# A change to a kernel

A Trainium2 kernel in raw Bass. Each change is traced through the code before it is run; then its result is given, and at the end why.

## The inputs

From the reference program:

~~~python
kernel_name = 'mk_adaln_d1_jaxref_r4_91c680'
~~~

The reference program's inputs, by name, type and shape:

~~~text
L0_attn_x: float32 [16, 512, 256]
L0_attn_Wq: float32 [512, 256]
L0_attn_Wkv_down: float32 [64, 256]
L0_attn_Wk_up: float32 [512, 64]
L0_attn_Wv_up: float32 [512, 64]
L0_attn_Wo: float32 [256, 512]
L0_ffn_Wr: float32 [256, 8]
L0_ffn_br: float32 [8]
L0_ffn_W1: float32 [8, 256, 1024]
L0_ffn_b1: float32 [8, 1024]
L0_ffn_W2: float32 [8, 1024, 256]
L0_ffn_b2: float32 [8, 256]
L0_ffn_gamma: float32 [256]
L0_ffn_beta: float32 [256]
L0_ffn_token_mask: int32 [4, 512]
L0_c: float32 [16, 256]
L0_wmod: float32 [256, 1536]
~~~

## The kernel

This version passes the check below. Parts that the changes do not touch are left out, as marked.

~~~python
from contextlib import ExitStack
import concourse.bass as bass
from concourse import mybir
F32, F32R = mybir.dt.float32, mybir.dt.float32r
U32, I32 = mybir.dt.uint32, mybir.dt.int32
ALU, ACT, AX = mybir.AluOpType, mybir.ActivationFunctionType, mybir.AxisListType
P = 128
NB, T, D = 16, 512, 256
H, R = 8, 64
KC = D // P
TC = T // P
NT = NB * T
NCH = NT // P
E, F = 8, 1024
# ... lines 15 to 19 left out
class Stream:
    def __init__(self, sem, per, step, base):
        self.sem, self.per, self.step, self.base = sem, per, step, base
    def done(self, ins):
        ins.then_inc(self.sem, self.step)
    def wait(self, eng, b, k):
        value = b * (self.per * self.step) + (k + 1) * self.step + self.base
        if not isinstance(value, int) or value > self.base:
            eng.wait_ge(self.sem, value)
def start(eng, streams):
    for stream in streams:
        if stream.base:
            eng.sem_inc(stream.sem, stream.base)
def snap(eng, x):
    return x if isinstance(x, int) else eng.snap(x)
class PairStream:
    def __init__(self, sem, parity):
        self.sem, self.parity = sem, parity
    def done(self, ins):
        ins.then_inc(self.sem, 16)
    def wait(self, eng, b):
        eng.wait_ge(self.sem, b * 8 + (16 - 8 * self.parity))
class Chain:
    def __init__(self, eng, sem):
        self.eng, self.sem, self.n = eng, sem, 0
    def __call__(self, ins):
        ins.then_inc(self.sem, 1)
        self.n += 1
        self.eng.wait_ge(self.sem, self.n)
def hi_lo_matmul(eng, out, lhs, rhs, first=True, last=True):
    eng.matmul(out, lhs[0], rhs[0], start=first, stop=False)
    eng.matmul(out, lhs[0], rhs[1], start=False, stop=False)
    return eng.matmul(out, lhs[1], rhs[0], start=False, stop=last)
# ... lines 53 to 63 left out
def build_program(nc, ap, out):
    top = ExitStack()
    with top:
        def sb(name, shape, dt=F32, ctx=top):
            return ctx.enter_context(nc.sbuf_tensor(name, shape, dt))
        def sem(name, ctx=top):
            return ctx.enter_context(nc.semaphore(name))
        PS = top.enter_context(nc.psum_tensor("PS", [P, 8, 512], F32))
        h2_dram = nc.dram_tensor("h2_rows", [NT + P, D], F32).ap()
        acc_dram = nc.dram_tensor("acc_rows", [NT + P, D], F32).ap()
        mod_dram = nc.dram_tensor("mod_rows", [NB, 5, D], F32).ap()
        ktab_dram = nc.dram_tensor("key_rows", [NT + P, E], F32).ap()
        m = dict(ktab_dram=ktab_dram, PS=PS, h2_dram=h2_dram, acc_dram=acc_dram, mod_dram=mod_dram)
        m["X1"] = sb("X1", [P, NCH, D])
        m["IDENT"] = sb("IDENT", [P, P])
        m["LOGITS"] = sb("LOGITS", [P, NCH, E])
        with ExitStack() as attn:
            def sba(name, shape, dt=F32):
                return sb(name, shape, dt, attn)
            for k, shape, dt in (
                    ("AH", [P, KC, H * R], F32R), ("AL", [P, KC, H * R], F32R),
                    ("DH", [P, KC, 2 * R], F32R), ("DL", [P, KC, 2 * R], F32R),
                    ("GH", [P, H // 2, D], F32R), ("GL", [P, H // 2, D], F32R),
                    ("EPSC", [P, TC], F32), ("HALF", [P, TC], F32), ("ONE5", [P, TC], F32), ("NEG1", [P, TC], F32),
                    ("WR", [P, KC, E], F32), ("BR", [P, E], F32),
                    ("SA", [P, KC, NB], F32), ("CA1", [P, KC, NB], F32),
                    ("K2", [P, 2, T], F32R), ("Q2", [P, H, T], F32R),
                    ("V1", [P, 2, TC, 2 * R], F32)):
                m[k] = sba(k, shape, dt)
            m["s_xin"] = [PairStream(sem(f"xin{j}"), j) for j in range(2)]
# ... lines 94 to 100 stand in the diff
        with ExitStack() as tiles:
            last_norm(nc, out, m, sem, lambda name, shape, dt=F32: sb(name, shape, dt, tiles))
def setup(nc, ap, m, sem):
    PS, IDENT = m["PS"], m["IDENT"]
    with ExitStack() as ctx:
        def sb(name, shape, dt=F32):
            return ctx.enter_context(nc.sbuf_tensor(name, shape, dt))
        C = sb("C", [NB, D]); SG = sb("SG", [NB, D]); ST = sb("STc", [P, KC, NB])
        WM = sb("WM", [P, KC, 6 * D])
        WQ = sb("WQ", [R, H, D]); WK = sb("WK", [R, H, R]); WV = sb("WV", [R, H, R])
        WO = sb("WO", [P, KC, H * R]); WOT = sb("WOT", [R, H, D]); WD = sb("WD", [R, D])
        GB = sb("GBs", [NB, 2, D])
        MR = sb("MR", [NB, 5, D])
        MA = sb("MA", [NB, 2, D]); ZERO = sb("ZERO", [P, D])
        s_in, s_w, s_id, s_const, s_out = (sem(x) for x in ("s_in", "s_w", "s_id", "s_const", "s_setout"))
        s_pe, s_act, s_dve, s_mr = (sem(x) for x in ("s_setpe", "s_setact", "s_setdve", "s_mr"))
# ... lines 117 to 121 left out
        with nc.Block() as block:
            @block.sync
            def _(sp):
                sp.dma_start(C[:, :], ap["L0_c"]).then_inc(s_in, 16)
                sp.dma_start(WM[:, :, :], ap["L0_wmod"].rearrange("(k p) n -> p k n", p=P)).then_inc(s_in, 16)
                for j, name in enumerate(("L0_ffn_gamma", "L0_ffn_beta")):
                    sp.dma_start(GB[:, j, :], ap[name].partition_broadcast(NB)).then_inc(s_in, 16)
# ... lines 129 to 134 left out
                sp.dma_start(m["BR"][:, :], ap["L0_ffn_br"].partition_broadcast(P)).then_inc(s_w, 16)
# ... lines 136 to 141 left out
                sp.dma_start(m["h2_dram"][NT:NT + P, :], ZERO[:, :]).then_inc(s_out, 16)
                sp.dma_start(m["acc_dram"][NT:NT + P, :], ZERO[:, :]).then_inc(s_out, 16)
# ... lines 144 to 146 left out
            def _(pool):
                pool.memset(IDENT[:, :], 0.0).then_inc(s_id, 1)
                pool.wait_ge(s_id, 1)
                pool.affine_select(out=IDENT[:, :], in_=IDENT[:, :], compare_op=ALU.not_equal, fill=1.0, base=0,
                                   pattern=[[-1, P]], channel_multiplier=1).then_inc(s_id, 1)
# ... lines 152 to 162 left out
            def _(act):
# ... lines 164 to 166 left out
                for j in range(2):
                    act.activation(m["DH"][:, :, j * R:(j + 1) * R], wdt_ps, ACT.Copy).then_inc(s_act, 1)
                act.wait_ge(s_pe, PE_A)
                for k in range(KC):
                    act.activation(m["AH"][:, k, :], PS[:, 3 + k, :], ACT.Copy, scale=float(R) ** -0.5).then_inc(s_act, 1)
                act.wait_ge(s_pe, PE_WOT)
                for j in range(4):
                    act.activation(WOT[:, 2 * j:2 * j + 2, :], PS[0:R, 4 + j, :].rearrange("p (h n) -> p h n", h=2),
                                   ACT.Copy).then_inc(s_act, 1)
                for j in range(4):
                    act.wait_ge(s_pe, PE_G + j)
                    for odd in range(2):
                        act.activation(m["GH"][odd * R:(odd + 1) * R, j, :], PS[0:R, j, odd * D:(odd + 1) * D],
                                       ACT.Copy).then_inc(s_act, 1)
# ... lines 181 to 223 left out
            def _(dve):
# ... lines 225 to 248 left out
                dve.tensor_tensor(MR[:, 4, :], MR[:, 4, :], GB[:, 0, :], ALU.mult).then_inc(s_mr, 1)
# ... lines 250 to 254 left out
def attention(nc, ap, m, sem, sb):
    PS, IDENT, X1, LOGITS = m["PS"], m["IDENT"], m["X1"], m["LOGITS"]
# ... lines 257 to 277 left out
    def S(name, per, step=1, base=1):
        streams.append(Stream(sem(name), per, step, base))
        return streams[-1]
# ... lines 281 to 286 left out
    s_y, s_x1, s_lgc = S("y", TC), S("x1", TC), S("lgc", 1)
# ... lines 288 to 293 left out
    s_modin = [PairStream(sem(f"modin{j}"), j) for j in range(2)]
# ... lines 295 to 308 left out
    ORDER = [j for n in range(UNITS) for j in JOBS.get(n, [])]
# ... lines 310 to 315 left out
    FREED = {"mrow": (s_mrow, 1), "proj": (s_y, 1), "q": (s_qlo, 2), "n1t": (s_nf, 1), "lat": (s_klo, 1),
# ... lines 317 to 323 left out
    def wait_job_bank(eng, b, job):
        at = ORDER.index(job) - 1
        while True:
            kind, idx, off = ORDER[at % len(ORDER)]
# ... lines 328 to 330 left out
            if banks[kind, idx, off] == banks[job] and exists(bb):
                stream, each = FREED[kind]
                stream.wait(eng, bb, idx * each + each - 1)
# ... lines 334 to 337 left out
    def batches(eng, body, looped=NB - 4):
        only = bass.OrderedEngineSet([eng.engine])
# ... lines 340 to 346 left out
    with nc.Block() as block:
        @block.sync
        def _(sp):
            def load_x(b, par, row):
                sp.dma_start(X1[:, bass.ds(row, TC), :], x_rows[:, bass.ds(row, TC), :]
                             ).then_inc(s_xin[par].sem, 16)
            def body(b, par):
                if not (isinstance(b, int) and b == -2) and exists(b + 3):
                    row = snap(sp, (b + 3) * TC)
                    s_stat[0].wait(sp, b + 1, 2 * TC - 1)
                    load_x(b + 3, 1 - par, row)
                for n in range(UNITS):
# ... lines 359 to 364 left out
                    if n == 31 and exists(b):
                        row = snap(sp, b + 0)
                        s_gbb.wait(sp, b - 1, TC - 1)
                        sp.dma_start(MODB[:, :, :], m["mod_dram"][bass.ds(row, 1), 0:4, :].rearrange("a j n -> (a j) n").partition_broadcast(P)
                                     ).then_inc(s_modin[par].sem, 16)
            batches(sp, body)
        @block.gpsimd
        def _(pool):
            start(pool, streams)
            def norm_scale(which, nb):
# ... lines 375 to 377 left out
                s_stat[which].wait(pool, nb, 2 * TC - 1)
                st.done(pool.tensor_tensor(v, var, EPSC[:, :], ALU.add))
                st.wait(pool, nb, 0)
                (s_xn1, s_xn2)[which].wait(pool, nb - 1, TC - 1)
                st.done(pool.tensor_tensor(y, v, HALF[:, :], ALU.pow))
                st.wait(pool, nb, 1)
                st.done(pool.tensor_tensor(t, y, y, ALU.mult))
                st.wait(pool, nb, 2)
                st.done(pool.tensor_tensor(t, t, v, ALU.mult))
                st.wait(pool, nb, 3)
                st.done(pool.tensor_tensor(t, t, HALF[:, :], ALU.mult))
                st.wait(pool, nb, 4)
                st.done(pool.tensor_tensor(t, t, ONE5[:, :], ALU.add))
                st.wait(pool, nb, 5)
                st.done(pool.tensor_tensor(y, y, t, ALU.mult))
                st.wait(pool, nb, 6)
                st.done(pool.tensor_tensor(t, mean, y, ALU.mult))
                st.wait(pool, nb, 7)
# ... lines 396 to 431 left out
        def _(act):
            def body(b, par):
                for n in range(UNITS):
# ... lines 435 to 439 left out
                    for job in JOBS.get(n, []):
                        kind, idx, off = job
# ... lines 442 to 483 left out
                    if n == 30 and exists(b - 1):
                        row = snap(act, (b - 1) * T)
                        s_hadd.wait(act, b - 1, TC - 1)
                        for dram in (m["h2_dram"], m["acc_dram"]):
                            rows = dram[bass.ds(row, T), :].rearrange("(c p) n -> p c n", p=P)
# ... lines 489 to 511 left out
        def _(dve):
            def gate(which, c):
                dve.memset(GATE[:, which * 8 + c:which * 8 + c + 1], 0.0)
            def norm_stats(which, nb, c):
                w, st = norm[which], s_stat[which]
                if c == 0:
                    s_norm[which].wait(dve, nb - 1, NORM_OPS - 1)
                gate(which, c)
                st.done(dve.bn_stats(w["s6"][:, c, :], X1[:, bass.ds(nb * TC + c, 1), :].rearrange("p c n -> p (c n)")))
                if c == TC - 1:
                    st.wait(dve, nb, c)
# ... lines 523 to 547 left out
            def body(b, par):
                pb, pp, nb = b - 1, 1 - par, b + 2
                for n in range(UNITS):
                    normalise(b, n, 0)
                    for job in [x for x in ORDER if (at_slot(x) + LAG[x[0]]) % UNITS == n]:
                        kind, idx, off = job
# ... lines 554 to 564 left out
                        elif kind == "proj":
# ... lines 566 to 569 left out
                            s_y.wait(dve, jb, idx)
# ... lines 571 to 594 left out
                    if n in (18, 20, 22, 24) and exists(nb):
                        if n == 18:
                            s_xin[par].wait(dve, nb)
# ... lines 598 to 600 left out
        def _(pe):
            def body(b, par):
                for n in range(UNITS):
# ... lines 604 to 621 left out
                    for job in JOBS.get(n, []):
                        kind, idx, off = job
# ... lines 624 to 632 left out
                        elif kind == "q":
                            s_nhi.wait(pe, jb, KC - 1)
                            s_nlo.wait(pe, jb, KC - 1)
                            cols = slice(2 * idx * R, 2 * (idx + 1) * R)
# ... lines 637 to 657 left out
                        elif kind == "proj":
                            s_xhi.wait(pe, jb, 3)
                            s_xlo.wait(pe, jb, 3)
                            rows = slice(idx * P, (idx + 1) * P)
                            for p in range(H // 2):
                                last = hi_lo_matmul(pe, bank[:, 0:D], (XH[:, p, rows], XL[:, p, rows]),
                                                    (GH[:, p, :], GL[:, p, :]), p == 0, p == H // 2 - 1)
                            s_proj.done(last)
                        elif kind == "h2t":
                            s_hadd.wait(pe, jb, idx)
                            for k in range(KC):
                                last = pe.transpose(bank[:, k * P:(k + 1) * P], H2[:, idx, k * P:(k + 1) * P], IDENT[:, :])
                            s_h2t.done(last)
                        elif kind == "lg":
                            s_h2c.wait(pe, jb, TC - 1)
                            for c in range(TC):
                                for k in range(KC):
                                    last = pe.matmul(bank[:, c * E:(c + 1) * E], H2T[:, c, k, :], WR[:, k, :],
                                                     start=(k == 0), stop=(k == KC - 1))
                            s_lg.done(last)
                    tb, u = unit(b, n - 1)
                    if exists(tb):
                        h, c, vp = u // TC, u % TC, (par + (n - 1) // UNITS) % 2
                        if c == 0:
                            s_x.wait(pe, tb, 4 * (h - 2) + 3)
                            s_v.wait(pe, tb, 0)
# ... lines 684 to 689 stand in the diff
    BIG = 127 * P
    SLOTC = E * CAP // P
    NDIG = 15
    RING = 8
    STEPS = 2 * NCH // RING
    EQ, OH1, OH2, L2 = (sb(x, [P, NCH, E]) for x in ("EQ", "OH1", "OH2", "L2"))
    KEY = sb("KEY", [P, TC, NS, E])
    M1, M2, I1, I2, EX, W1, W2, DEN = (sb(x, [P, NCH]) for x in ("M1", "M2", "I1", "I2", "EX", "W1", "W2", "DENr"))
    RANK8 = sb("RANK8", [P, E])
    KT, JUNK, GT, EQT, SEL, SCAN, DST, ZT = (sb(x, [P, T]) for x in ("KT", "JUNK", "GT", "EQT", "SEL", "SCAN", "DST", "ZT"))
    DIFF, DIFM = sb("DIFF", [P, P], I32), sb("DIFM", [P, P], I32)
    SAME, LOWER, ONES = sb("SAME", [P, P]), sb("LOWER", [P, P]), sb("ONES", [P, P])
    DIGU, DIGF = sb("DIGU", [P, NDIG + 1, 4], U32), sb("DIGF", [P, NDIG])
    CAND, CNTS = sb("CAND", [P, 2, 4], U32), sb("CNTS", [P, 4])
    PASS, DIG = sb("PASS", [P, 3]), sb("DIG", [P, 1], U32)
    CNT = sb("CNT", [P, 8])
    ECOLI, ECOL = sb("ECOLI", [P, 1], I32), sb("ECOL", [P, 1])
    D1, D12 = sb("D1", [P, NCH]), sb("D12", [P, 2, NCH])
    DI, AI, BI = (sb(x, [P, 2 * NCH], U32) for x in ("DI", "AI", "BI"))
    AF, BF = sb("AF", [P, 2 * NCH]), sb("BF", [P, 2 * NCH])
    TOK1, IOT = sb("TOK1", [P, 2, NCH]), sb("IOT", [P, P])
    OB, OE, OA = sb("OB", [P, 2, RING, P]), sb("OE", [P, 2, RING, SLOTC]), sb("OA", [P, 2, RING, SLOTC])
# ... lines 712 to 722 stand in the diff
    dt_ps = PS[:, 4, :]
    list_ps, nb_ps = PS[:, 5, 0:SLOTC], PS[:, 6, 0:E]
    def by_expert(x):
        return x.unsqueeze(2).broadcast_to([P, NCH, E])
    with nc.Block() as block:
        @block.gpsimd
        def _(pool):
            n = [0]
            def link(ins):
                ins.then_inc(s_pool, 1)
                n[0] += 1
                pool.wait_ge(s_pool, n[0])
            link(pool.iota(RANK8[:, :], pattern=[[-1, E]], base=E, channel_multiplier=0, allow_small_or_imprecise_dtypes=True))
            link(pool.iota(DIFF[:, :], pattern=[[1, P]], base=P, channel_multiplier=-1))
            link(pool.iota(ECOLI[:, :], pattern=[[0, 1]], base=0, channel_multiplier=1))
            link(pool.iota(IOT[:, :], pattern=[[1, P]], base=0, channel_multiplier=0, allow_small_or_imprecise_dtypes=True))
            link(pool.iota(SPARE[:, :], pattern=[[0, 1]], base=NT + 1, channel_multiplier=1, allow_small_or_imprecise_dtypes=True))
            for j in range(2):
                link(pool.iota(TOK1[:, j, :].rearrange("p (a b) -> p a b", a=TC), pattern=[[P, TC], [TC * P, NS]], base=1,
                               channel_multiplier=1, allow_small_or_imprecise_dtypes=True))
# ... lines 743 to 752 left out
            with pool.Fori(0, STEPS // 2) as i:
                for par in range(2):
                    j = i * 2 + par
                    pool.wait_ge(s_oe, j + 1)
                    pool.tensor_tensor(OA[:, par, :, :], OE[:, par, :, :],
                                       tok[:, bass.ds(j * RING, RING)].unsqueeze(2).broadcast_to([P, RING, SLOTC]),
                                       ALU.mult).then_inc(s_oa, 1)
        @block.scalar
        def _(act):
            act.wait_ge(s_dd, 1)
            act.activation(EX[:, :], DEN[:, :], ACT.Exp).then_inc(s_exp, 1)
            act.wait_ge(s_kt, 1)
# ... lines 765 to 776 stand in the diff
            pe.wait_ge(s_key, TC)
            for q in range(TC):
                last = pe.transpose(kt_ps[:, q * P:(q + 1) * P], KEY[:, q, :, :].rearrange("p c e -> p (c e)"), IDENT[:, :])
            last.then_inc(s_kt, 1)
            pe.wait_ge(s_dve, MASKS_DONE)
            with pe.Fori(0, NDIG) as i:
                pe.wait_ge(s_cnt, i * 3 + 3)
                pe.matmul(cnt_ps, SAME[:, :], CNTS[:, 1:4], start=True, stop=True).then_inc(s_sum, 1)
            pe.wait_ge(s_tot, 1)
# ... lines 786 to 791 left out
            for q in range(TC):
                last = pe.transpose(dt_ps[:, q * P:(q + 1) * P], DST[:, q * P:(q + 1) * P], IDENT[:, :])
            last.then_inc(s_dt, 1)
            pe.matmul(nb_ps, ONES[:, :], NBD[:, :], start=True, stop=True).then_inc(s_nb, 1)
# ... lines 796 to 807 left out
        def _(dve):
            n = [0]
            def link(ins):
                ins.then_inc(s_dve, 1)
                n[0] += 1
                dve.wait_ge(s_dve, n[0])
# ... lines 814 to 828 left out
            dve.sem_inc(s_dd, 1)
# ... lines 830 to 841 left out
            for q in range(TC):
                dve.scalar_tensor_tensor(out=KEY[:, q, :, :], in0=EQ[:, q::TC, :], scalar=-1.0, in1=OH1[:, q::TC, :],
                                         op0=ALU.add, op1=ALU.add).then_inc(s_key, 1)
            dve.wait_ge(s_pool, POOL_CONSTS)
            dve.tensor_copy(CAND[:, 0, :].bitcast(F32), DIGU[:, 0, :].bitcast(F32)).then_inc(s_db, 1)
            dve.wait_ge(s_exp, 2)
            def digit(d, par):
                dve.wait_ge(s_db, d + 1)
# ... lines 850 to 853 left out
                dve.tensor_scalar(PASS[:, :], cnt_ps, float(CAP), DIGF[:, bass.ds(d, 1)], ALU.is_ge, ALU.mult).then_inc(s_ab, 1)
                dve.wait_ge(s_ab, d * 2 + 1)
                dve.scalar_tensor_tensor(out=DIG[:, :], in0=PASS[:, 0:1], scalar=PASS[:, 1:2], in1=PASS[:, 2:3],
                                         op0=ALU.add, op1=ALU.add).then_inc(s_ab, 1)
                dve.wait_ge(s_ab, d * 2 + 2)
                dve.scalar_tensor_tensor(out=CAND[:, 1 - par, :], in0=DIGU[:, bass.ds(d + 1, 1), :].rearrange("p a v -> p (a v)"),
                                         scalar=DIG[:, :], in1=CAND[:, par, 0:1].broadcast_to([P, 4]), op0=ALU.bitwise_or,
                                         op1=ALU.bitwise_or).then_inc(s_db, 1)
# ... lines 862 to 865 left out
            dve.wait_ge(s_db, NDIG + 1)
# ... lines 867 to 869 left out
            dve.sem_inc(s_tot, 1)
            link(dve.tensor_tensor_scan(SCAN[:, :], EQT[:, :], ZT[:, :], 0.0, ALU.add, ALU.add))
            link(dve.tensor_scalar(ECOLI[:, :], ECOLI[:, :], E - 1, None, ALU.bitwise_and))
            link(dve.tensor_scalar(ECOL[:, :], ECOLI[:, :], float(CAP), float(-1 - BIG), ALU.mult, ALU.add))
            dve.wait_ge(s_sum, NDIG + 1)
            link(dve.tensor_scalar(CNT[:, 4:5], tot_ps, -1.0, float(CAP), ALU.mult, ALU.add))
            link(dve.tensor_tensor(CNT[:, 4:5], CNT[:, 4:5], off_ps, ALU.subtract))
            link(dve.scalar_tensor_tensor(out=SEL[:, :], in0=SCAN[:, :], scalar=CNT[:, 4:5], in1=EQT[:, :],
                                          op0=ALU.is_le, op1=ALU.mult))
            link(dve.tensor_tensor(SEL[:, :], SEL[:, :], GT[:, :], ALU.add))
            link(dve.tensor_reduce(CNT[:, 3:4], SEL[:, :], AX.X, ALU.add))
            dve.sem_inc(s_tot, 1)
            link(dve.tensor_tensor_scan(SCAN[:, :], SEL[:, :], ZT[:, :], 0.0, ALU.add, ALU.add))
            dve.wait_ge(s_sum, NDIG + 2)
            link(dve.tensor_tensor(CNT[:, 5:6], ECOL[:, :], off_ps, ALU.add))
            link(dve.scalar_tensor_tensor(out=DST[:, :], in0=SCAN[:, :], scalar=CNT[:, 5:6], in1=SEL[:, :],
                                          op0=ALU.add, op1=ALU.mult))
            link(dve.tensor_scalar(CNT[:, 6:7], tot_ps, 0.0, None, ALU.is_gt))
            for j in range(1, -(-CAP // BLK)):
                link(dve.scalar_tensor_tensor(out=CNT[:, 6:7], in0=tot_ps, scalar=float(j * BLK), in1=CNT[:, 6:7],
                                              op0=ALU.is_gt, op1=ALU.add))
# ... lines 891 to 906 stand in the diff
            link(dve.tensor_tensor(EQ[:, :, :], by_tok, by_expert(D12[:, 0, :]), ALU.is_equal))
            link(dve.scalar_tensor_tensor(out=EQ[:, :, :], in0=EQ[:, :, :], scalar=float(BIG), in1=by_tok,
                                          op0=ALU.mult, op1=ALU.add))
            link(dve.tensor_reduce(D12[:, 1, :], EQ[:, :, :], AX.X, ALU.min))
            link(dve.tensor_scalar(DI[:, :], D12[:, :, :].rearrange("p j n -> p (j n)"), float(BIG), None, ALU.add))
            link(dve.tensor_scalar(AI[:, :], DI[:, :], 7, None, ALU.logical_shift_right))
            link(dve.tensor_scalar(BI[:, :], DI[:, :], P - 1, None, ALU.bitwise_and))
            link(dve.tensor_copy(BF[:, :], BI[:, :]))
            link(dve.tensor_copy(AF[:, :], AI[:, :]))
            dve.sem_inc(s_dd, 1)
            with dve.Fori(0, STEPS // 2) as i:
                for par in range(2):
                    j = i * 2 + par
                    dve.wait_ge(s_mm, j + 1)
                    dve.tensor_tensor(OE[:, par, :, :], IOT[:, 0:SLOTC].unsqueeze(1).broadcast_to([P, RING, SLOTC]),
                                      AF[:, bass.ds(j * RING, RING)].unsqueeze(2).broadcast_to([P, RING, SLOTC]),
                                      ALU.is_equal).then_inc(s_oe, 1)
                    dve.tensor_tensor(OB[:, par, :, :], IOT[:, :].unsqueeze(1).broadcast_to([P, RING, P]),
                                      BF[:, bass.ds(j * RING, RING)].unsqueeze(2).broadcast_to([P, RING, P]),
                                      ALU.is_equal).then_inc(s_ob, 1)
            dve.wait_ge(s_list, 1)
            link(dve.tensor_scalar(LF[:, :], list_ps, 0.0, SPARE[:, :], ALU.is_equal, ALU.mult))
            link(dve.scalar_tensor_tensor(out=m["IDX"][:, :], in0=list_ps, scalar=-1.0, in1=LF[:, :], op0=ALU.add, op1=ALU.add))
def experts(nc, ap, m, sem, sb):
    PS, IDENT, IDX, INFO = m["PS"], m["IDENT"], m["IDX"], m["INFO"]
    FC, BT = F // P, BLK // P
# ... lines 933 to 943 stand in the diff
    streams = []
# ... lines 945 to 1124 stand in the diff
    GC, GROUPS = GB * TC, NB // GB
    A, GBG = sb("A", [P, NCH, D]), sb("GBG", [P, NB, D])
    S6, MV = sb("S6", [P, 2, GC, 6]), sb("MV", [P, 2, GC, 2])
    VAR, Y, TMP, NMR = (sb(x, [P, 2, GC]) for x in ("VAR", "Yr", "TMP", "NMR"))
    GATE = sb("GATEt", [P, 2 * (GB + 1)])
    OPS = 2 * GC + 1 + GB + RSQRT_OPS
    def S(name, per, step=1, base=1):
        return Stream(sem(name), per, step, base)
    s_in = [[S(f"tin{par}{q}", 1, 16) for q in range(GB)] for par in range(2)]
    s_n, s_xn, s_mul, s_add = ([S(f"{x}{par}", per) for par in range(2)] for x, per in (
        ("tn", OPS), ("txn", GC), ("tmul", GB), ("tadd", GB)))
    s_gbg, s_out = sem("tgbg"), sem("tout")
    acc_rows = m["acc_dram"][0:NT, :].rearrange("(c p) n -> p c n", p=P)
    out_rows = out.rearrange("b (c p) n -> p (b c) n", p=P)
    def chunk(i, par, c):
        return A[:, bass.ds((i * 2 + par) * GC + c, 1), :].rearrange("p c n -> p (c n)")
    with nc.Block() as block:
        @block.sync
        def _(sp):
            start(sp, s_in[0] + s_in[1])
            with sp.Fori(0, GROUPS // 2) as i:
                for par in range(2):
                    for q in range(GB):
                        row = sp.snap((i * 2 + par) * GC + q * TC)
                        s_n[par].wait(sp, i, -1)
                        s_in[par][q].done(sp.dma_start(A[:, bass.ds(row, TC), :], acc_rows[:, bass.ds(row, TC), :]))
            with sp.Fori(0, GROUPS // 2) as i:
                for par in range(2):
                    for q in range(GB):
                        row = sp.snap((i * 2 + par) * GC + q * TC)
                        s_add[par].wait(sp, i, q)
                        sp.dma_start(out_rows[:, bass.ds(row, TC), :], X1[:, bass.ds(row, TC), :]).then_inc(s_out, 16)
# ... lines 1157 to 1196 left out
        def _(act):
            start(act, s_xn)
            s_in[1][GB - 1].wait(act, 0, 0)
            act.dma_start(GBG[:, :, :], m["mod_dram"][:, 4, :].partition_broadcast(P)).then_inc(s_gbg, 16)
# ... lines 1201 to 1207 left out
        def _(pool):
            start(pool, s_add)
            with pool.Fori(0, GROUPS // 2) as i:
                for par in range(2):
                    for q in range(GB):
                        row = pool.snap((i * 2 + par) * GC + q * TC)
# ... lines 1214 to 1229 left out
~~~

## The check

Each version is built for the chip and then run in the instruction-level simulator with its race detector on. The run must end, and the outputs must be finite and agree with the reference within bounds. A version can fail by a data race, a semaphore race, a deadlock, NaN or inf, wrong values, a read of memory that it has not written, or a refusal by the build. The simulator fills memory that was never written with NaN and refuses most reads of bytes that still belong to an earlier tile.

## Change 1, to the kernel above

~~~diff
--- before.py
+++ after.py
@@ -94,7 +94,10 @@
             setup(nc, ap, m, sem)
             attention(nc, ap, m, sem, sba)
         m["IDX"] = sb("IDX", [P, E * CAP // P], U32)
-        m["INFO"] = sb("INFO", [1, 4 * E], I32)
+        m["INFO"] = sb("INFO", [1, 3 * E + 2], I32)
+        m["W1F"], m["W2F"] = sb("W1F", [P, KC, F]), sb("W2F", [P, F // P, D])
+        m["B1R"], m["B2"] = sb("B1R", [E * F // P, P]), sb("B2", [P, E, D])
+        m["s_w1"], m["s_w2"], m["s_b"] = Stream(sem("fw1"), 1, 16, 0), Stream(sem("fw2"), 1, 16, 0), sem("fb")
         for phase in (route, experts):
             with ExitStack() as tiles:
                 phase(nc, ap, m, sem, lambda name, shape, dt=F32: sb(name, shape, dt, tiles))
@@ -684,6 +687,9 @@
                         s_exp.wait(pe, tb, u)
                         s_pv.done(pe.matmul(pv_bank(h), V1[:, vp, c, :], PF[:, u % 4, :], start=(c == 0), stop=(c == TC - 1)))
             batches(pe, body)
+def weight_rows(ap):
+    return (ap["L0_ffn_W1"].rearrange("e (k p) f -> p (e k) f", p=P),
+            ap["L0_ffn_W2"].rearrange("e (f p) n -> p (e f) n", p=P))
 def route(nc, ap, m, sem, sb):
     PS, IDENT, LOGITS = m["PS"], m["IDENT"], m["LOGITS"]
     NS = NCH // TC
@@ -712,11 +718,12 @@
     ZP = sb("ZP", [P, P])
     SPARE, LF = sb("SPARE", [P, 1]), sb("LF", [P, SLOTC])
     NBR, NBD = sb("NBR", [1, 6, E]), sb("NBD", [P, E])
+    PICK, PICKS, TABLE = sb("PICK", [1, E, E]), sb("PICKS", [1, 3, E, E]), sb("TABLE", [1, 3 * E + 2])
     ktab = m["ktab_dram"]
     s_pool, s_dve, s_exp, s_key, s_tab = (sem(x) for x in ("s_rpool", "s_rdve", "s_rexp", "s_rkey", "s_rtab"))
     s_kt, s_sum, s_cnt, s_tot, s_dt = (sem(x) for x in ("s_rkt", "s_rsum", "s_rcnt", "s_rtot", "s_rdt"))
     s_ob, s_oa, s_mm, s_list, s_nb, s_dd = (sem(x) for x in ("s_rob", "s_roa", "s_rmm", "s_rlist", "s_rnb", "s_rdd"))
-    s_db, s_ab, s_oe = sem("s_rdb"), sem("s_rab"), sem("s_roe")
+    s_db, s_ab, s_oe, s_info = sem("s_rdb"), sem("s_rab"), sem("s_roe"), sem("s_rinfo")
     POOL_CONSTS, MASKS_DONE = 7 + 4 * NDIG + 5, 3
     kt_ps = PS[:, 0, :]
     cnt_ps, off_ps, tot_ps = PS[:, 1, 0:3], PS[:, 2, 0:1], PS[:, 3, 0:1]
@@ -765,12 +772,20 @@
             act.activation(KT[:, :], kt_ps, ACT.Copy).then_inc(s_exp, 1)
         @block.sync
         def _(sp):
+            sp.dma_start(m["B1R"][:, :], ap["L0_ffn_b1"].rearrange("e (f p) -> (e f) p", p=P)).then_inc(m["s_b"], 16)
+            sp.dma_start(m["B2"][:, :, :], ap["L0_ffn_b2"].partition_broadcast(P)).then_inc(m["s_b"], 16)
             sp.wait_ge(s_key, TC)
             rows = ktab[0:NT, :].rearrange("(c q p) e -> q p c e", p=P, q=TC)
             for q in range(TC):
                 sp.dma_start(rows[q], KEY[:, q, :, :]).then_inc(s_tab, 16)
             sp.wait_ge(s_pool, POOL_CONSTS)
             sp.dma_start(ktab[NT:NT + P, :], ZP[:, 0:E]).then_inc(s_tab, 16)
+            sp.wait_ge(s_info, 1)
+            e = sp.value_load(m["INFO"][0:1, 0:1], min_val=0, max_val=E - 1)
+            w1, w2 = weight_rows(ap)
+            k_row, f_row = sp.snap(e * KC), sp.snap(e * (F // P))
+            m["s_w1"].done(sp.dma_start(m["W1F"][:, :, :], w1[:, bass.ds(k_row, KC), :]))
+            m["s_w2"].done(sp.dma_start(m["W2F"][:, :, :], w2[:, bass.ds(f_row, F // P), :]))
             sp.wait_ge(s_tab, 16 * (TC + 1))
         @block.tensor
         def _(pe):
@@ -891,16 +906,26 @@
             link(dve.tensor_scalar(NBD[:, :], IDENT[:, 0:E], CNT[:, 6:7], None, ALU.mult))
             dve.sem_inc(s_tot, 1)
             dve.wait_ge(s_nb, 1)
-            nb, act_, cum, cua, z = (NBR[:, j, :] for j in range(5))
-            link(dve.tensor_copy(nb, nb_ps[0:1, :]))
-            link(dve.tensor_scalar(act_, nb, 0.0, None, ALU.is_gt))
+            eid, nb, cum, act_, cua, z = (NBR[:, j, :] for j in range(6))
+            link(dve.tensor_copy(eid, IOT[0:1, 0:E]))
+            link(dve.tensor_scalar(act_, nb_ps[0:1, :], 0.0, None, ALU.is_gt))
+            link(dve.scalar_tensor_tensor(out=nb, in0=act_, scalar=2.0, in1=nb_ps[0:1, :], op0=ALU.mult, op1=ALU.max))
             link(dve.memset(z, 0.0))
             link(dve.tensor_tensor_scan(cum, nb, z, 0.0, ALU.add, ALU.add))
             link(dve.tensor_tensor_scan(cua, act_, z, 0.0, ALU.add, ALU.add))
+            link(dve.tensor_copy(TABLE[:, 3 * E:3 * E + 1], cua[:, E - 1:E]))
+            link(dve.tensor_copy(TABLE[:, 3 * E + 1:3 * E + 2], cum[:, E - 1:E]))
             link(dve.tensor_tensor(cum, cum, nb, ALU.subtract))
             link(dve.tensor_tensor(cua, cua, act_, ALU.subtract))
-            for j, row in enumerate((nb, cum, cua)):
-                link(dve.tensor_copy(m["INFO"][:, j * E:(j + 1) * E], row))
+            link(dve.tensor_tensor(PICK[:, :, :], cua.unsqueeze(1).broadcast_to([1, E, E]),
+                                   IOT[0:1, 0:E].unsqueeze(2).broadcast_to([1, E, E]), ALU.is_equal))
+            link(dve.tensor_tensor(PICK[:, :, :], PICK[:, :, :], act_.unsqueeze(1).broadcast_to([1, E, E]), ALU.mult))
+            for j in range(3):
+                link(dve.tensor_tensor(PICKS[:, j, :, :], PICK[:, :, :], NBR[:, j, :].unsqueeze(1).broadcast_to([1, E, E]),
+                                       ALU.mult))
+            link(dve.tensor_reduce(TABLE[:, 0:3 * E].rearrange("p (j a) -> p j a", j=3), PICKS[:, :, :, :], AX.X, ALU.add))
+            link(dve.tensor_copy(m["INFO"][:, :], TABLE[:, :]))
+            dve.sem_inc(s_info, 1)
             dve.wait_ge(s_dt, 1)
             by_tok = dt_ps.rearrange("p (n e) -> p n e", e=E)
             link(dve.tensor_reduce(D12[:, 0, :], by_tok, AX.X, ALU.min))
@@ -933,11 +958,12 @@
     MAXB = CAP // BLK
     GATES_USED = 4 + BT
     assert CAP % BLK == 0
-    W1F, W2F = sb("W1F", [P, KC, F]), sb("W2F", [P, FC, D])
+    W1F, W2F, B1R, B2 = (m[x] for x in ("W1F", "W2F", "B1R", "B2"))
     W1H, W1L = sb("W1H", [P, KC, F], F32R), sb("W1L", [P, KC, F], F32R)
     W2H, W2L = sb("W2H", [P, FC, D], F32R), sb("W2L", [P, FC, D], F32R)
-    B1R, B1, B2 = sb("B1R", [E * FC, P]), sb("B1", [P, E * FC]), sb("B2", [P, E, D])
-    XG, GK, TOKG, TOKS = sb("XG", [P, BT, D]), sb("GK", [P, BT, E]), sb("TOKG", [P, BT], U32), sb("TOKS", [P, BT], U32)
+    B1, DUMMY = sb("B1", [P, E * FC]), sb("DUMMY", [P, 2])
+    XG, GK = sb("XG", [P, BT, D]), sb("GK", [P, BT, E])
+    TOKG, TOKP, TOKQ, TOKS = (sb(x, [P, BT], U32) for x in ("TOKG", "TOKP", "TOKQ", "TOKS"))
     XTH, XTL = sb("XTH", [P, KC, BLK], F32R), sb("XTL", [P, KC, BLK], F32R)
     HF, HH, HL = sb("HF", [P, 4, BLK]), sb("HH", [P, 4, BLK], F32R), sb("HL", [P, 4, BLK], F32R)
     YB, YS, GATES, GATE = sb("YB", [P, BT, D]), sb("YS", [P, BT, D]), sb("GATES", [P, BT]), sb("GATEp", [P, GATES_USED + 1])
@@ -945,180 +971,215 @@
     def S(name, per, step=1, base=1):
         streams.append(Stream(sem(name), per, step, base))
         return streams[-1]
-    s_w1, s_w2 = S("fw1", 1, 16), S("fw2", 1, 16)
+    s_w1, s_w2, s_b = m["s_w1"], m["s_w2"], m["s_b"]
     s_w1h, s_w2h, s_w1l, s_w2l = S("fw1h", 1), S("fw2h", 1), S("fw1l", 1), S("fw2l", 1)
     s_gx, s_gk, s_sc = S("fgx", 1, 16 * BT, 0), S("fgk", 1, 16 * BT, 0), S("fsc", BT, 16, 0)
-    s_tokg, s_toks = S("ftokg", BT), S("ftoks", 1)
-    s_t, s_m1, s_m2, s_gate, s_yb = S("ft", 1), S("fm1", FC), S("fm2", FC), S("fgate", BT), S("fyb", BT)
-    s_xh, s_xl, s_gelu, s_hh, s_hl, s_y = S("fxh", KC), S("fxl", KC), S("fgelu", FC), S("fhh", FC), S("fhl", FC), S("fy", BT)
-    s_init, s_b, s_b1t, s_b1 = sem("finit"), sem("fb"), sem("fb1t"), sem("fb1")
+    s_tokg, s_toks = S("ftokg", BT + 2), S("ftoks", 1)
+    s_t, s_m1, s_m2, s_gate, s_yb = S("ft", 1), S("fm1", FC), S("fm2", FC, 1, 4), S("fgate", BT), S("fyb", BT)
+    s_xh, s_xl, s_gelu, s_hh, s_hl = S("fxh", KC), S("fxl", KC), S("fgelu", FC, 1, 4), S("fhh", FC), S("fhl", FC, 1, 4)
+    s_y = S("fy", BT, 1, 2 * BT + 1)
+    s_init, s_b1t, s_b1 = sem("finit"), sem("fb1t"), sem("fb1")
     xt_bank = PS[:, 0, :]
     xt = xt_bank.rearrange("p (k n) -> p k n", k=KC)
     def h_bank(f):
         return PS[:, 1 + f % 4, 0:BLK]
     def y_bank(t):
         return PS[:, 5 + t, 0:D]
-    def each(eng, expert, block):
-        with eng.Fori(0, E) as e:
-            nb = eng.value_load(INFO[0:1, bass.ds(e, 1)], min_val=0, max_val=MAXB)
-            g0 = eng.value_load(INFO[0:1, bass.ds(e + E, 1)], min_val=0, max_val=E * MAXB)
-            a = eng.value_load(INFO[0:1, bass.ds(e + 2 * E, 1)], min_val=0, max_val=E)
-            with eng.If(nb > 0):
-                if expert is not None:
-                    expert(e, a, g0)
-                if block is not None:
-                    with eng.Fori(0, nb) as k:
-                        block(e, a, g0 + k, k)
+    def actives(eng):
+        return eng.value_load(INFO[0:1, 3 * E:3 * E + 1], min_val=1, max_val=E)
+    def each(eng, first, middle, last):
+        with eng.Fori(0, actives(eng)) as a:
+            e = eng.value_load(INFO[0:1, bass.ds(a, 1)], min_val=0, max_val=E - 1)
+            nb = eng.value_load(INFO[0:1, bass.ds(a + E, 1)], min_val=2, max_val=MAXB)
+            g0 = eng.value_load(INFO[0:1, bass.ds(a + 2 * E, 1)], min_val=0, max_val=E * MAXB)
+            if first is not None:
+                first(e, a, g0)
+            with eng.Fori(0, nb - 1) as k:
+                middle(e, a, g0 + k, k)
+            last(e, a, g0 + nb - 1, nb - 1)
     with nc.Block() as blk:
         @blk.sync
         def _(sp):
-            w1 = ap["L0_ffn_W1"].rearrange("e (k p) f -> p (e k) f", p=P)
-            w2 = ap["L0_ffn_W2"].rearrange("e (f p) n -> p (e f) n", p=P)
-            sp.dma_start(B1R[:, :], ap["L0_ffn_b1"].rearrange("e (f p) -> (e f) p", p=P)).then_inc(s_b, 16)
-            sp.dma_start(B2[:, :, :], ap["L0_ffn_b2"].partition_broadcast(P)).then_inc(s_b, 16)
-            def expert(e, a, g):
+            w1, w2 = weight_rows(ap)
+            nact = actives(sp)
+            with sp.Fori(0, nact) as a:
+                e = sp.value_load(INFO[0:1, bass.ds(a + 1, 1)], min_val=0, max_val=E - 1)
                 k_row, f_row = sp.snap(e * KC), sp.snap(e * FC)
-                s_w1l.wait(sp, a, -1)
+                s_w1l.wait(sp, a, 0)
                 s_w1.done(sp.dma_start(W1F[:, :, :], w1[:, bass.ds(k_row, KC), :]))
-                s_w2l.wait(sp, a, -1)
+                s_w2l.wait(sp, a, 0)
                 s_w2.done(sp.dma_start(W2F[:, :, :], w2[:, bass.ds(f_row, FC), :]))
-            each(sp, expert, None)
+            s_w1.wait(sp, nact, 0)
+            s_w2.wait(sp, nact, 0)
         @blk.gpsimd
         def _(pool):
             start(pool, streams)
-            pool.iota(TOKS[:, :].bitcast(I32), pattern=[[0, BT]], base=NT, channel_multiplier=1).then_inc(s_init, 1)
+            for tile in (TOKP, TOKG):
+                pool.iota(tile[:, :].bitcast(I32), pattern=[[0, BT]], base=NT, channel_multiplier=1).then_inc(s_init, 1)
             pool.memset(YS[:, :, :], 0.0).then_inc(s_init, 1)
             pool.memset(GATE[:, :], 0.0).then_inc(s_init, 1)
-            pool.wait_ge(s_init, 3)
+            pool.wait_ge(s_init, 4)
             def gate(j):
                 pool.tensor_tensor(GATE[:, j:j + 1], GATE[:, GATES_USED:], GATE[:, GATES_USED:], ALU.add)
-            def scatter(g):
-                s_y.wait(pool, g, -1)
-                for t in range(BT):
-                    if t:
-                        s_sc.wait(pool, g, t - 1)
-                    gate(4 + t)
-                    off = bass.IndirectOffsetOnAxis(ap=TOKS[:, t:t + 1], axis=0)
-                    s_sc.done(pool.indirect_dma_start(out=m["acc_dram"], out_offset=off, in_=YS[:, t, :], in_offset=None,
-                                                      compute_op=ALU.add))
+            def scatter(g, t):
+                gate(4 + t)
+                off = bass.IndirectOffsetOnAxis(ap=TOKS[:, t:t + 1], axis=0)
+                s_sc.done(pool.indirect_dma_start(out=m["acc_dram"], out_offset=off, in_=YS[:, t, :], in_offset=None,
+                                                  compute_op=ALU.add))
+            def shift(g):
+                s_toks.wait(pool, g, -1)
+                s_tokg.done(pool.tensor_copy(TOKQ[:, :], TOKP[:, :]))
+                s_tokg.wait(pool, g, 0)
+                s_tokg.done(pool.tensor_copy(TOKP[:, :], TOKG[:, :]))
+                s_tokg.wait(pool, g, 1)
+            def take(g):
+                s_sc.wait(pool, g, -1)
+                gate(3)
+                s_toks.done(pool.tensor_copy(TOKS[:, :], TOKQ[:, :]))
+                s_toks.wait(pool, g, 0)
+                s_y.wait(pool, g - 2, BT - 1)
             def block(e, a, g, k):
-                s_toks.wait(pool, g, -1)
-                gate(0)
+                shift(g)
                 for t in range(BT):
                     s_tokg.done(pool.tensor_copy(TOKG[:, t:t + 1], IDX[:, bass.ds(e * (CAP // P) + k * BT + t, 1)]))
-                s_tokg.wait(pool, g, BT - 1)
+                s_tokg.wait(pool, g, BT + 1)
                 s_t.wait(pool, g, -1)
                 gate(1)
                 for t in range(BT):
                     off = bass.IndirectOffsetOnAxis(ap=TOKG[:, t:t + 1], axis=0)
                     pool.indirect_dma_start(out=XG[:, t, :], out_offset=None, in_=m["h2_dram"], in_offset=off).then_inc(s_gx.sem, 16)
+                take(g)
+                scatter(g, 0)
                 s_gate.wait(pool, g, -1)
                 gate(2)
                 for t in range(BT):
                     off = bass.IndirectOffsetOnAxis(ap=TOKG[:, t:t + 1], axis=0)
                     pool.indirect_dma_start(out=GK[:, t, :], out_offset=None, in_=m["ktab_dram"], in_offset=off).then_inc(s_gk.sem, 16)
-                scatter(g)
-                s_sc.wait(pool, g, BT - 1)
-                gate(3)
-                s_toks.done(pool.tensor_copy(TOKS[:, :], TOKG[:, :]))
-            each(pool, None, block)
-            total = (pool.value_load(INFO[0:1, E - 1:E], min_val=0, max_val=MAXB)
-                     + pool.value_load(INFO[0:1, 2 * E - 1:2 * E], min_val=0, max_val=E * MAXB))
-            s_toks.wait(pool, total, -1)
-            scatter(total)
-            s_sc.wait(pool, total, BT - 1)
+                for t in range(1, BT):
+                    s_sc.wait(pool, g, t - 1)
+                    scatter(g, t)
+            each(pool, None, block, block)
+            total = pool.value_load(INFO[0:1, 3 * E + 1:3 * E + 2], min_val=2, max_val=E * MAXB)
+            for late in range(2):
+                shift(total + late)
+                for t in range(BT):
+                    s_tokg.done(pool.tensor_copy(TOKG[:, t:t + 1], TOKP[:, t:t + 1]))
+                s_tokg.wait(pool, total + late, BT + 1)
+                take(total + late)
+                for t in range(BT):
+                    if t:
+                        s_sc.wait(pool, total + late, t - 1)
+                    scatter(total + late, t)
+            s_sc.wait(pool, total + 1, BT - 1)
         @blk.scalar
         def _(act):
             def expert(e, a, g):
+                act.activation(DUMMY[:, 0:1], IDENT[:, 0:1], ACT.Copy)
                 s_w1.wait(act, a, 0)
-                s_m2.wait(act, g, -1)
+                s_m1.wait(act, g, -1)
                 s_w1h.done(act.activation(W1H[:, :, :], W1F[:, :, :], ACT.Copy))
                 s_w2.wait(act, a, 0)
+                s_m2.wait(act, g, -1)
                 s_w2h.done(act.activation(W2H[:, :, :], W2F[:, :, :], ACT.Copy))
             def block(e, a, g, k):
+                act.activation(DUMMY[:, 1:2], IDENT[:, 0:1], ACT.Gelu)
                 for f in range(FC):
                     s_m1.wait(act, g, f)
-                    s_hl.wait(act, g, max(f - 4, -1))
+                    s_hl.wait(act, g, f - 4)
                     s_gelu.done(act.activation(HF[:, f % 4, :], h_bank(f), ACT.Gelu, bias=B1[:, bass.ds(e * FC + f, 1)]))
             act.wait_ge(s_b1t, 1)
             act.activation(B1[:, :], xt_bank[:, 0:E * FC], ACT.Copy).then_inc(s_b1, 1)
             act.wait_ge(s_b1, 1)
-            each(act, expert, block)
+            each(act, expert, block, block)
         @blk.vector
         def _(dve):
-            def expert(e, a, g):
-                s_w1h.wait(dve, a, 0)
-                s_w1l.done(dve.tensor_tensor(W1L[:, :, :], W1F[:, :, :], W1H[:, :, :].bitcast(F32), ALU.subtract))
-                s_w2h.wait(dve, a, 0)
-                s_w2l.done(dve.tensor_tensor(W2L[:, :, :], W2F[:, :, :], W2H[:, :, :].bitcast(F32), ALU.subtract))
-            def block(e, a, g, k):
+            def split_tokens(g):
                 s_t.wait(dve, g, 0)
                 s_m1.wait(dve, g, -1)
                 for c in range(KC):
                     s_xh.done(dve.tensor_copy(XTH[:, c, :], xt[:, c, :]))
-                for c in range(KC):
                     s_xh.wait(dve, g, c)
                     s_xl.done(dve.tensor_tensor(XTL[:, c, :], xt[:, c, :], XTH[:, c, :].bitcast(F32), ALU.subtract))
-                s_gk.wait(dve, g, 0)
-                s_y.wait(dve, g, -1)
-                for t in range(BT):
-                    s_gate.done(dve.tensor_copy(GATES[:, t:t + 1], GK[:, t, bass.ds(e, 1)]))
-                b2 = B2[:, bass.ds(e, 1), :].rearrange("p a n -> p (a n)")
-                s_gate.wait(dve, g, BT - 1)
-                for t in range(BT):
-                    s_yb.done(dve.tensor_scalar(YB[:, t, :], b2, GATES[:, t:t + 1], None, ALU.mult))
+            def expert(e, a, g):
+                s_w1h.wait(dve, a, 0)
+                s_w1l.done(dve.tensor_tensor(W1L[:, :, :], W1F[:, :, :], W1H[:, :, :].bitcast(F32), ALU.subtract))
+                split_tokens(g)
+                s_w2h.wait(dve, a, 0)
+                s_w2l.done(dve.tensor_tensor(W2L[:, :, :], W2F[:, :, :], W2H[:, :, :].bitcast(F32), ALU.subtract))
+            def block(e, a, g, more):
                 for f in range(FC):
                     s_gelu.wait(dve, g, f)
-                    s_m2.wait(dve, g, max(f - 4, -1))
+                    s_m2.wait(dve, g, f - 4)
                     s_hh.done(dve.tensor_copy(HH[:, f % 4, :], HF[:, f % 4, :]))
                     s_hh.wait(dve, g, f)
                     s_hl.done(dve.tensor_tensor(HL[:, f % 4, :], HF[:, f % 4, :], HH[:, f % 4, :].bitcast(F32), ALU.subtract))
-                s_sc.wait(dve, g, BT - 1)
+                    if f == 2:
+                        s_gk.wait(dve, g, 0)
+                        s_y.wait(dve, g, -1)
+                        for t in range(BT):
+                            s_gate.done(dve.tensor_copy(GATES[:, t:t + 1], GK[:, t, bass.ds(e, 1)]))
+                        b2 = B2[:, bass.ds(e, 1), :].rearrange("p a n -> p (a n)")
+                        s_gate.wait(dve, g, BT - 1)
+                        for t in range(BT):
+                            s_yb.done(dve.tensor_scalar(YB[:, t, :], b2, GATES[:, t:t + 1], None, ALU.mult))
+                if more:
+                    split_tokens(g + 1)
+                s_sc.wait(dve, g + 1, BT - 1)
                 s_m2.wait(dve, g, FC - 1)
                 s_yb.wait(dve, g, BT - 1)
                 for t in range(BT):
                     s_y.done(dve.scalar_tensor_tensor(out=YS[:, t, :], in0=y_bank(t), scalar=GATES[:, t:t + 1], in1=YB[:, t, :],
                                                       op0=ALU.mult, op1=ALU.add))
             dve.wait_ge(s_b, 32)
-            each(dve, expert, block)
+            each(dve, expert, lambda e, a, g, k: block(e, a, g, True), lambda e, a, g, k: block(e, a, g, False))
         @blk.tensor
         def _(pe):
-            def block(e, a, g, k):
+            def transposes(g):
                 s_gx.wait(pe, g, 0)
                 s_xl.wait(pe, g, -1)
                 for c in range(KC):
                     for t in range(BT):
                         last = pe.transpose(xt_bank[:, c * BLK + t * P:c * BLK + (t + 1) * P], XG[:, t, c * P:(c + 1) * P], IDENT[:, :])
                 s_t.done(last)
+            def mm1(g, f):
+                s_gelu.wait(pe, g, f - 4)
+                cols = slice(f * P, (f + 1) * P)
+                for c in range(KC):
+                    if f == 0:
+                        s_xl.wait(pe, g, c)
+                    last = hi_lo_matmul(pe, h_bank(f), (W1H[:, c, cols], W1L[:, c, cols]),
+                                        (XTH[:, c, :], XTL[:, c, :]), c == 0, c == KC - 1)
+                s_m1.done(last)
+            def mm2(a, g, f):
+                if f == 0:
+                    s_w2l.wait(pe, a, 0)
+                    s_y.wait(pe, g, -1)
+                s_hl.wait(pe, g, f)
+                for t in range(BT):
+                    rows = slice(t * P, (t + 1) * P)
+                    last = hi_lo_matmul(pe, y_bank(t), (HH[:, f % 4, rows], HL[:, f % 4, rows]),
+                                        (W2H[:, f, :], W2L[:, f, :]), f == 0, f == FC - 1)
+                s_m2.done(last)
+            def expert(e, a, g):
+                transposes(g)
                 s_w1l.wait(pe, a, 0)
-                def mm1(f):
-                    s_gelu.wait(pe, g, max(f - 4, -1))
-                    cols = slice(f * P, (f + 1) * P)
-                    for c in range(KC):
-                        if f == 0:
-                            s_xl.wait(pe, g, c)
-                        last = hi_lo_matmul(pe, h_bank(f), (W1H[:, c, cols], W1L[:, c, cols]),
-                                            (XTH[:, c, :], XTL[:, c, :]), c == 0, c == KC - 1)
-                    s_m1.done(last)
-                def mm2(f):
-                    if f == 0:
-                        s_w2l.wait(pe, a, 0)
-                        s_y.wait(pe, g, -1)
-                    s_hl.wait(pe, g, f)
-                    for t in range(BT):
-                        rows = slice(t * P, (t + 1) * P)
-                        last = hi_lo_matmul(pe, y_bank(t), (HH[:, f % 4, rows], HL[:, f % 4, rows]),
-                                            (W2H[:, f, :], W2L[:, f, :]), f == 0, f == FC - 1)
-                    s_m2.done(last)
-                for f in range(FC + 2):
-                    if f < FC:
-                        mm1(f)
-                    if f >= 2:
-                        mm2(f - 2)
+                mm1(g, 0)
+                mm1(g, 1)
+            def block(e, a, g, more):
+                for f in range(2, FC):
+                    mm1(g, f)
+                    if f == 4 and more:
+                        transposes(g + 1)
+                    mm2(a, g, f - 2)
+                mm2(a, g, FC - 2)
+                mm2(a, g, FC - 1)
+                if more:
+                    mm1(g + 1, 0)
+                    mm1(g + 1, 1)
             pe.wait_ge(s_b, 32)
             pe.transpose(xt_bank[:, 0:E * FC], B1R[:, :], IDENT[0:E * FC, 0:E * FC]).then_inc(s_b1t, 1)
             pe.wait_ge(s_b1, 1)
-            each(pe, None, block)
+            each(pe, expert, lambda e, a, g, k: block(e, a, g, True), lambda e, a, g, k: block(e, a, g, False))
 def last_norm(nc, out, m, sem, sb):
     X1 = m["X1"]
     GB = 4
~~~

### Trace

1. Hunks in order.
 - Top level: INFO becomes [1, 3E+2]. W1F, W2F, B1R, B2 and the semaphores fw1, fw2, fb move to the outer scope.
 - `weight_rows` is new.
 - Route: PICK, PICKS, TABLE and s_rinfo are new. SP loads B1R, B2 and the first expert's weights. DVE builds a table of active experts only.
 - Experts, tiles: DUMMY, TOKP and TOKQ are new. Bases change (s_m2, s_gelu, s_hl to 4, s_y to 2·BT+1), and s_tokg gets per = BT+2.
 - Experts, loops: `each` drops the If and splits off the last block. SP prefetches the next weights, Pool scatters two blocks late, and PE and DVE start block g+1 inside block g.

2. Constants. `xt_bank` is 512 columns, split with k=KC=2, and `xt[:, c, :]` is copied into `XTH[:, c, :]` of width BLK, so BLK=256 and BT=2. FC=8. Unselected tokens have DST 0, so DI is at least BIG and AI at least 127. Those must fall outside the SLOTC columns, so SLOTC ≤ 127; with `CAP % BLK == 0` this gives CAP ≤ 1792 and MAXB ≤ 7.

3. Space. The long-lived additions are W1F 8192, W2F 8192, B1R 512 and B2 8192 bytes, about 24.5 KiB per partition. The last phase holds X1 65536, LOGITS 2048, A 65536, GBG 16384, these four and small tiles: under 185 KiB. The Trainium skill's SBUF page gives about 208 KiB usable. Route's printed tiles are smaller than A plus GBG. Space closes.

4. Table. `act_` is (count > 0) and `nb` is max(2·act, count). The inclusive sums go to TABLE[24] and TABLE[25] before the subtraction, so they hold the active count and the block total. PICK[a,e] = (cua[e]==a)·act[e], and PICKS[j] multiplies by eid, nb, cum in NBR rows 0, 1, 2. The reduction over e yields INFO[a], INFO[a+8] and INFO[a+16], the indices `each` reads. Each operation is a `link`, so each waits for the one before. PSUM appears as one input only. IOT comes from Pool and DVE has passed `dve.wait_ge(s_pool, POOL_CONSTS)`. Correct and written before use.

5. A forced second block for a small expert reads IDX slots with no token. These hold SPARE − 1 = NT+p, the spare rows, which are unique per partition. Key row and gate there are zero. It needs only MAXB ≥ 2; CAP itself is in lines left out.

6. SP in route: `sp.wait_ge(s_info, 1)` follows a `sem_inc` that DVE issues after the INFO copy's own wait, so the load sees INFO. DVE needs nothing that SP issues after this wait, so no cycle forms. Nothing waits for the W1F load here; ACT does in the next block, with `s_w1.wait(act, 0, 0)` = 16.

7. SP in experts. Trip a loads INFO[a+1]. With all 8 active, a=7 reads INFO[8], which is nb of slot 0, not an expert. Can it exceed `max_val=E - 1`? By step 2 nb ≤ 7, so rows stay inside W1 and W2. With fewer active the entry is 0. The extra load is unused. Loads total 1+nact and the end waits for 16·nact+16: equal. W1F is rewritten after `s_w1l.wait(sp, a, 0)`, and W1L's write follows W1H's read through s_w1h. W2F is the same.

8. Bases. s_w1 and s_w2 have base 0 and are not in `streams`, so Pool does not raise them. s_gelu at g=0, f=0 waits for 0−4+1+4 = 1, and start gives 4. `s_y.wait(pool, g - 2, BT - 1)` at g=0 is −4+2+5 = 3 against 5. At g=2 it is 7, which needs two writes: block 0 complete. No value falls below 1.

9. Token shift. g=0: TOKQ=spare, TOKP=spare, TOKG=idx0, TOKS=spare. g=1: TOKQ=spare, TOKP=idx0, TOKS=spare. g=2: TOKQ=idx0, so scatter 2 writes block 0. At total and total+1 the scatters write blocks total−2 and total−1. s_tokg gets 4 per g in the loop and in the tail, as per=BT+2 says. s_init is raised by two iotas and two memsets: 4.

10. YS. DVE writes block g after `s_sc.wait(dve, g + 1, BT - 1)`, and scatter g+1 carries block g−1. Scatters 0 and 1 carry the memset zeros to spare rows. Block 0 cannot enter YS before scatter 1 ends. Scatters run one at a time: `take` waits s_sc(g,−1) and t=1 waits t=0.

11. TOKG against the gathers' offset reads. GK's gather of g uses TOKG, and block g+1 overwrites it with no wait on s_gk. Pool does pass `s_tokg.wait(pool, g, 1)` on a later Pool instruction first. The skill's DMA page has Q7 cores generating these descriptors, which suggests that the index is consumed on Pool's side. This is the weakest ordering, since a completed DMA no longer stands between. XG is protected by s_t, GK by s_gate, and each full count is met only by its own block's DMAs.

12. Cycle test, middle block g. PE at f=4 wants XG of g+1. Pool reaches it after `s_gate.wait(pool, g, -1)` (gates of g−1) and y(g−2), both already done. DVE's y(g) wants scatter g+1, which wants transposes(g), y(g−1) and gates(g), all earlier in program order. PE's mm2(g+1,0) wants y(g). No cycle. In a last block, `more` is false and Pool's g+1 is the next expert's first block, needing transposes(g), y(g−1) and gates(g). After the final block the tail's first pass supplies scatter total.

13. XTH, XTL and the xt bank. `split_tokens(g+1)` waits s_t(g+1) and all of mm1(g); mm1(g,7) is issued without needing the split. Transposes(g+1) wait for all XTL of g, so PE does not write bank 0 while DVE reads it.

14. Rings. HF slot f%4 waits s_hl(f−4), HH and HL wait s_m2(f−4), the PSUM bank waits s_gelu(f−4). At f=0 of g+1 each asks for index 4 of g, which is the last user of that slot. Banks 5 and 6 are read after s_m2(g,7) and restarted after y(g). Banks are disjoint.

15. Weights. W1H is rewritten after all prior mm1, W2H after all prior mm2. W1L and W2L follow through s_w1h and s_w2h. PE waits s_w1l(a) before mm1, and mm2 waits s_w2l(a).

16. DUMMY: two columns written by ACT alone, read by nobody, from IDENT, which is set. Between two writes of a column, ACT passes s_hl waits that cover its earlier Gelus. `actives` has min 1 and `nb - 1` ≥ 1, so no loop is empty.

17. Weighing. No certain fault was found. The riskiest new access is the delayed scatter from YS, closed by `s_sc.wait(dve, g + 1, BT - 1)` with `s_y.wait(pool, g - 2, BT - 1)`. The remaining doubt is TOKG's reuse in step 11, which would be a data race. The forecast is a pass.

Verdict before the run: it passes the check (chance of passing: 77 in 100).

### Result

The version failed with a data race.

~~~text
RaceCondition: Single-core race (core 0)
WRITE(TOKG) without proper synchronization with prior op READ(TOKG) that updates fgk to 16, but this WRITE only waited on fgk >= 0.
Prior Instruction I-8568 :  PL DMACopy out=[dt.float32@GK_set:[[16, 128], [1, 8]]] in=[dt.float32@key_rows_set:[[8, 8320], [1, 8]], dt.uint32@TOKG_set:[[2, 128], [1, 1]], R[Pool_last_index_8566]] queue=qPoolDynamic mode=Copy oob_is_err=True cce_op=AluOpType.bypass single_packet=False ant_dge_precooked=False  update:S[fgk]+=16
Current Instruction I-8512 :  PL TensorCopy out=[dt.uint32@TOKG_set:[[2, 128], [1, 1]]] in=[dt.uint32@IDX_set:R[Pool_tmp_8521][[80, 128], [1, 1]]]  update:S[ftokg]++1
~~~

## Why change 1 failed

Another version passed the same check. Against the failing version (the hunks that bear on the fault; 6 others are left out):

~~~diff
--- before.py
+++ after.py
@@ -1028,16 +1027,17 @@
                                                   compute_op=ALU.add))
             def shift(g):
                 s_toks.wait(pool, g, -1)
+                gate(4 + BT)
                 s_tokg.done(pool.tensor_copy(TOKQ[:, :], TOKP[:, :]))
                 s_tokg.wait(pool, g, 0)
+                gate(5 + BT)
                 s_tokg.done(pool.tensor_copy(TOKP[:, :], TOKG[:, :]))
                 s_tokg.wait(pool, g, 1)
+                gate(6 + BT)
             def take(g):
-                s_sc.wait(pool, g, -1)
-                gate(3)
                 s_toks.done(pool.tensor_copy(TOKS[:, :], TOKQ[:, :]))
                 s_toks.wait(pool, g, 0)
-                s_y.wait(pool, g - 2, BT - 1)
+                s_y.wait(pool, g, -BT - 1)
             def block(e, a, g, k):
                 shift(g)
                 for t in range(BT):
@@ -1058,6 +1058,11 @@
                 for t in range(1, BT):
                     s_sc.wait(pool, g, t - 1)
                     scatter(g, t)
+                s_gx.wait(pool, g, 0)
+                s_gk.wait(pool, g, 0)
+                gate(0)
+                s_sc.wait(pool, g, BT - 1)
+                gate(3)
             each(pool, None, block, block)
             total = pool.value_load(INFO[0:1, 3 * E + 1:3 * E + 2], min_val=2, max_val=E * MAXB)
             for late in range(2):
~~~

The message names the pair. I-8568 is a `GK` gather that takes its offsets from `TOKG`. It raises `fgk` to 16, so it is the first gather (t=0) of g=0. I-8512 is the copy from `IDX` into `TOKG`, most likely in block 1. Its ordering waited only for `fgk >= 0`.

In the failing `block`, Pool issues the `GK` gathers, then `scatter(g, 1)`, and goes on to `shift(g + 1)` and the `TOKG` copies. On that path there is no `s_gk` wait. `s_sc.wait(pool, g, -1)` stands in `take`, and the next `s_gate.wait` comes later still; both follow the copies.

The earlier kernel had no `s_gk` wait on Pool either. There every scatter followed the `GK` gathers on the Pool queue, and `s_sc.wait(pool, g, BT - 1)` preceded the next `TOKG` write. That wait is likely what protected it.

The repair ends `block` with `s_gk.wait(pool, g, 0)` and `gate(0)`, and moves the `s_sc` wait there. The full count of 32 means both gathers have landed, so this is a cure.

The deciding rule, that a gather holds its offset tile until its completion is waited for, comes from the message; that the completion of a later write on the same rings can stand in for it is likely, since the earlier kernel passed with that wait alone. Chip harm is unclear: the Trainium skill has Q7 cores build the descriptors.

The trace in hindsight. Step 11 reached the exact place: "block g+1 overwrites it with no wait on s_gk". It even saw that "a completed DMA no longer stands between". It then set this aside because Q7 cores generate the descriptors, "which suggests that the index is consumed on Pool's side". Nothing printed says that the offset read ends at issue. The `s_tokg.wait(pool, g, 1)` it leaned on covers only Pool's own copies, not the DMA.

The code already showed the need. `take(g + 1)` holds the first `s_sc` wait for a scatter issued after the `GK` gathers, and it comes after the `TOKG` copies; in the earlier kernel that wait came before them. The `XG` gather has cover of the earlier kind, `scatter(g, 0)` followed by `s_sc.wait(pool, g, 0)`. The `GK` gather has none.

Step 17 named this race yet ranked it below a pass. Step 2's bound of 7 for MAXB holds but is loose: the `80` in the message gives 80·128/8 = 1280 slots and 5 blocks. Step 8's "No value falls below 1" is false: `s_sc` has base 0, so `s_sc.wait(pool, g, -1)` asks for 0 at g=0, which is harmless.

To carry over. When a change moves a DMA-completion wait later, check that the offset tile of every earlier indirect gather is still held by a completed wait before that tile is rewritten, and do not close it by guessing that offsets are read at issue.
